# A change to a kernel

A Trainium2 kernel in Tile. Each change is traced through the code before it is run; then its result is given, and at the end why.

## The inputs

From the reference program:

~~~python
kernel_name = 'mk_seq_preln_d1_jaxref_r8_549cf1'
_drawn_inputs = setup_inputs
def setup_inputs(seed: int=0):
    np.random.seed(seed)
    _w = jnp.asarray
    def _L0_attn_setup():
        import jax, jax.numpy as jnp
        import numpy as np
        EPS = 1e-05
        HEADS = 16
        DIM_HEAD = 64
        SCALE = DIM_HEAD ** (-0.5)
        def _layernorm(x, g, b):
            mu = jnp.mean(x, axis=-1, keepdims=True)
            var = jnp.var(x, axis=-1, keepdims=True)
            return (x - mu) * jax.lax.rsqrt(var + EPS) * g + b
        key = jax.random.key(seed)
        ks = jax.random.split(key, 4)
        b, n, dim = (2, 256, 128)
        inner = HEADS * DIM_HEAD
        x = jax.random.normal(ks[0], (b, n, dim), dtype=jnp.float32)
        Wq = jax.random.normal(ks[1], (dim, inner), dtype=jnp.float32) * dim ** (-0.5)
        Wkv = jax.random.normal(ks[2], (dim, 2 * DIM_HEAD), dtype=jnp.float32) * dim ** (-0.5)
        Wo = jax.random.normal(ks[3], (inner, dim), dtype=jnp.float32) * inner ** (-0.5)
        return {'x': x, 'ln1_g': jnp.ones((dim,), jnp.float32), 'ln1_b': jnp.zeros((dim,), jnp.float32), 'Wq': Wq, 'Wkv': Wkv, 'Wo': Wo, 'ln2_g': jnp.ones((dim,), jnp.float32), 'ln2_b': jnp.zeros((dim,), jnp.float32)}
    _L0_attn_in = _L0_attn_setup()
    def _L0_ffn_setup():
        import jax, jax.numpy as jnp
        import numpy as np
        H = 128
        F = 512
        E = 8
        TOP_K = 2
        B, S = (1, 256)
        key = jax.random.key(seed)
        k0, k1, k2, k3 = jax.random.split(key, 4)
        hidden_states = jax.random.normal(k0, (B, S, H), dtype=jnp.float32)
        gate_w = jax.random.normal(k1, (E, H), dtype=jnp.float32) * 0.02
        gate_up_w = jax.random.normal(k2, (E, 2 * F, H), dtype=jnp.float32) * 0.02
        down_w = jax.random.normal(k3, (E, H, F), dtype=jnp.float32) * 0.02
        return {'hidden_states': hidden_states, 'gate_w': gate_w, 'gate_up_w': gate_up_w, 'down_w': down_w}
    _L0_ffn_in = _L0_ffn_setup()
    _d = {'L0_attn_x': _L0_attn_in['x'], 'L0_attn_ln1_g': _L0_attn_in['ln1_g'], 'L0_attn_ln1_b': _L0_attn_in['ln1_b'], 'L0_attn_Wq': _L0_attn_in['Wq'], 'L0_attn_Wkv': _L0_attn_in['Wkv'], 'L0_attn_Wo': _L0_attn_in['Wo'], 'L0_attn_ln2_g': _L0_attn_in['ln2_g'], 'L0_attn_ln2_b': _L0_attn_in['ln2_b'], 'L0_ffn_gate_w': _L0_ffn_in['gate_w'], 'L0_ffn_gate_up_w': _L0_ffn_in['gate_up_w'], 'L0_ffn_down_w': _L0_ffn_in['down_w']}
    _x0 = _d['L0_attn_x']
    _d['L0_attn_x'] = jax.random.normal(jax.random.fold_in(jax.random.key(seed), 1), (4, 512, 128), dtype=_x0.dtype)
    del _x0
    return _d
def setup_inputs(seed=0):
    import zlib
    import numpy as np
    out = dict(_drawn_inputs(seed))
    spreads = {'L0_attn_ln1_g': (1.0, 0.2),
     'L0_attn_ln1_b': (0.0, 0.1),
     'L0_attn_ln2_g': (1.0, 0.2),
     'L0_attn_ln2_b': (0.0, 0.1)}
    factors = {'L0_ffn_gate_w': 8.0, 'L0_ffn_gate_up_w': 8.0, 'L0_ffn_down_w': 8.0}
    for name, (base, spread) in spreads.items():
        noise = np.random.default_rng([zlib.crc32(name.encode()), seed]).standard_normal(out[name].shape)
        drawn = base * np.exp(spread * noise) if base else spread * noise
        out[name] = jnp.asarray(drawn.astype(out[name].dtype))
    for name, factor in factors.items():
        out[name] = (out[name] * factor).astype(out[name].dtype)
    return out
~~~

## The kernel

This version passes the check below.

~~~python
from contextlib import ExitStack
import concourse.bass as bass
import concourse.tile as tile
from concourse import mybir
from concourse.masks import make_identity
from concourse._compat import with_exitstack
F32 = mybir.dt.float32
I32 = mybir.dt.int32
U32 = mybir.dt.uint32
AF = mybir.ActivationFunctionType
ALU = mybir.AluOpType
AX = mybir.AxisListType
EPS = 1e-05
HEADS = 16
DH = 64
SCALE = DH ** (-0.5)
TURN = 3
TOP_K = 2
WIDE = 256
ROW = 144
NONE = 8192
@with_exitstack
def tile_attention_then_moe(
    ctx: ExitStack,
    tc: tile.TileContext,
    x: bass.AP,
    g1: bass.AP,
    b1: bass.AP,
    wq: bass.AP,
    wkv: bass.AP,
    wo: bass.AP,
    g2: bass.AP,
    b2: bass.AP,
    gate_t: bass.AP,
    gu_t: bass.AP,
    down_t: bass.AP,
    out: bass.AP,
):
    nc = tc.nc
    P = 128
    B, S, D = x.shape
    NT = S // P
    NP = HEADS // 2
    E, F2 = gu_t.shape[1:]
    F = F2 // 2
    NF = F // P
    const = ctx.enter_context(tc.tile_pool(name="const", bufs=1))
    p2 = ctx.enter_context(tc.tile_pool(name="p2", bufs=2))
    p1 = ctx.enter_context(tc.tile_pool(name="p1", bufs=1))
    once = ctx.enter_context(tc.tile_pool(name="once", bufs=1))
    p5 = ctx.enter_context(tc.tile_pool(name="p5", bufs=5))
    p3 = ctx.enter_context(tc.tile_pool(name="p3", bufs=3))
    small = ctx.enter_context(tc.tile_pool(name="small", bufs=4))
    ps_sc = ctx.enter_context(tc.tile_pool(name="ps_sc", bufs=2, space=bass.MemoryType.PSUM))
    ps_tp = ctx.enter_context(tc.tile_pool(name="ps_tp", bufs=3, space=bass.MemoryType.PSUM))
    ps_av = ctx.enter_context(tc.tile_pool(name="ps_av", bufs=1, space=bass.MemoryType.PSUM))
    N = B * S
    NCH = WIDE // P
    GROUPS = [(b, range(NT)) for b in range(B - 1)]
    GROUPS += [(B - 1, range(NT - 1)), (B - 1, range(NT - 1, NT))]
    FULL = []
    n = 0
    for b, ts in GROUPS:
        n += len(ts) * P * TOP_K
        FULL.append(max(0, (n - E * (WIDE - 1) + WIDE - 1) // WIDE))
    STARTS = [0] + FULL[:-1]
    TILES = STARTS[-1] + (n - STARTS[-1] * WIDE + E * (WIDE - 1)) // WIDE
    STARTS.append(TILES)
    spare = E * N
    dram = ctx.enter_context(tc.tile_pool(name="dram", bufs=1, space=bass.MemoryType.DRAM))
    slots = dram.tile([E * N + WIDE, ROW], F32, tag="slots", name="slots")
    parts = dram.tile([TOP_K * N, D], F32, tag="parts", name="parts")
    xs = []
    for b in range(B):
        xb = const.tile([P, NT, D], F32, tag=f"x{b}", name=f"x{b}")
        nc.sync.dma_start(xb, x[b].rearrange("(p c) d -> p c d", p=P))
        xs.append(xb)
    g1_sb = const.tile([P, 1], F32, tag="g1", name="g1_sb")
    b1_sb = const.tile([P, 1], F32, tag="b1", name="b1_sb")
    nc.scalar.dma_start(g1_sb, g1.rearrange("(p o) -> p o", o=1))
    nc.scalar.dma_start(b1_sb, b1.rearrange("(p o) -> p o", o=1))
    wkk = const.tile([P, 2, DH], F32, tag="wkk", name="wkk")
    wv = const.tile([P, DH], F32, tag="wv", name="wv")
    for j in range(2):
        nc.scalar.dma_start(wkk[:, j, :], wkv[:, 0:DH])
    nc.scalar.dma_start(wv, wkv[:, DH : 2 * DH])
    wq_sb = const.tile([P, NP, P], F32, tag="wq", name="wq_sb")
    nc.scalar.dma_start(wq_sb, wq.rearrange("d (c i) -> d c i", i=P))
    wo_sb = const.tile([P, NP, D], F32, tag="wo", name="wo_sb")
    nc.sync.dma_start(wo_sb, wo.rearrange("(c p) d -> p c d", p=P))
    g2_sb = const.tile([P, D], F32, tag="g2", name="g2_sb")
    b2_sb = const.tile([P, D], F32, tag="b2", name="b2_sb")
    nc.sync.dma_start(g2_sb, g2.partition_broadcast(P))
    nc.sync.dma_start(b2_sb, b2.partition_broadcast(P))
    gate_sb = const.tile([P, E], F32, tag="gate", name="gate_sb")
    nc.sync.dma_start(gate_sb, gate_t)
    ident = const.tile([P, P], F32, tag="ident", name="ident")
    make_identity(nc, ident)
    neg_half = const.tile([P, NT], F32, tag="neg_half", name="neg_half")
    nc.gpsimd.memset(neg_half, -0.5)
    rank = const.tile([P, NT, E], F32, tag="rank", name="rank")
    for e in range(E):
        nc.gpsimd.memset(rank[:, :, e : e + 1], float(E - e))
    below = const.tile([P, 2, P], F32, tag="below", name="below")
    nc.gpsimd.memset(below, 1.0)
    nc.gpsimd.affine_select(
        below[:, 0, :], below[:, 0, :], [[1, P]], ALU.is_gt, 0.0, base=0, channel_multiplier=-1
    )
    def numbers(what, shape, pattern, base=0, channel=0):
        t = const.tile(shape, F32, tag=what, name=what)
        nc.gpsimd.iota(
            t, pattern, base=base, channel_multiplier=channel, allow_small_or_imprecise_dtypes=True
        )
        return t
    token = numbers("token", [P, B, NT], [[TOP_K * S, B], [1, NT]], base=-NONE, channel=TOP_K * NT)
    first = numbers("first", [P, E], [[N, E]])
    expert = numbers("expert", [P, E], [[1, E]])
    tile_no = numbers("tile_no", [P, TILES], [[1, TILES]])
    tile_at = numbers("tile_at", [P, TILES], [[WIDE, TILES]], base=-spare)
    full = numbers("full", [P, N // WIDE + 1], [[WIDE, N // WIDE + 1]])
    upto = const.tile([P, E, E], F32, tag="upto", name="upto")
    nc.gpsimd.memset(upto, 1.0)
    nc.gpsimd.affine_select(
        upto, upto, [[1, E], [-1, E]], ALU.is_ge, 0.0, base=0, channel_multiplier=0
    )
    free = const.tile([P, E], F32, tag="free", name="free")
    nc.gpsimd.tensor_copy(free, first)
    taken = const.tile([P, E], F32, tag="taken", name="taken")
    nc.gpsimd.tensor_copy(taken, first)
    gap = const.tile([1, 1], F32, tag="gap", name="gap")
    PER = 10
    assert (E * N + WIDE) % (PER * P) == 0
    blank = const.tile([P, PER, ROW], F32, tag="blank", name="blank")
    nc.gpsimd.memset(blank, 0.0)
    for g in range(0, (E * N + WIDE) // P, PER):
        nc.sync.dma_start(
            slots[g * P : (g + PER) * P, :].rearrange("(g p) d -> p g d", p=P), blank
        )
    def normalize(dst, src, tag):
        n = src.shape[1]
        st = small.tile([P, n, 6], F32, tag="st", name=f"st_{tag}")
        mv = small.tile([P, n, 2], F32, tag="mv", name=f"mv_{tag}")
        for c in range(n):
            nc.vector.bn_stats(st[:, c, :], src[:, c, :])
        yield
        for c in range(n):
            nc.vector.bn_aggr(mv[:, c, :], st[:, c, :])
        ve = small.tile([P, n], F32, tag="ve", name=f"ve_{tag}")
        nc.vector.tensor_scalar_add(ve, mv[:, :, 1], EPS)
        rstd = small.tile([P, n], F32, tag="rstd", name=f"rstd_{tag}")
        nc.gpsimd.tensor_tensor(rstd, ve, neg_half[:, 0:n], ALU.pow)
        yield
        for c in range(n):
            nc.gpsimd.tensor_scalar(
                dst[:, c, :], src[:, c, :], mv[:, c, 0:1], rstd[:, c : c + 1],
                ALU.subtract, ALU.mult,
            )
        yield
    def apart(others, scatter):
        for other in others + (read if others is filled else []):
            tc.declare_no_dep(scatter.ins, other.ins, reason="each token's rows are its own")
        others.append(scatter)
        nc.gpsimd.memset(gap, 0.0)
    def follow(ins, scatters):
        for scatter in scatters:
            tc.add_manual_dep(
                ins.ins, scatter.ins.name,
                mybir.DependencyInfo(mybir.DependencyClass.Sync, mybir.DependencyReason.DATA),
                reason="reads what was scattered",
            )
    def project(b):
        y = p2.tile([P, NT, D], F32, tag="ln", name=f"y_{b}")
        yield from normalize(y, xs[b], f"a{b}")
        xn = p2.tile([P, NT, D], F32, tag="ln", name=f"xn_{b}")
        yield from normalize(xn, y, f"b{b}")
        yield
        tp = ps_tp.tile([P, NT, P], F32, tag="tp", name=f"tp_x_{b}")
        for c in range(NT):
            nc.tensor.transpose(tp[:, c, :], xn[:, c, :], ident)
        xnT = p1.tile([P, NT, P], F32, tag="xnT", name=f"xnT_{b}")
        nc.vector.tensor_scalar(xnT, tp, g1_sb, b1_sb, ALU.mult, ALU.add)
        xnT_flat = xnT.rearrange("p c t -> p (c t)")
        yield
        kp = ps_tp.tile([P, S], F32, tag="tp", name=f"kp_{b}")
        nc.tensor.matmul(kp, wkk.rearrange("p j d -> p (j d)"), xnT_flat, start=True, stop=True)
        kT = p2.tile([P, S], F32, tag="kT", name=f"kT_{b}")
        nc.scalar.copy(kT, kp)
        yield
        vp = ps_tp.tile([P, NT, DH], F32, tag="tp", name=f"vp_{b}")
        for c in range(NT):
            nc.tensor.matmul(vp[:, c, :], xnT[:, c, :], wv, start=True, stop=True)
        v = p2.tile([P, NT, DH], F32, tag="v", name=f"v_{b}")
        nc.vector.tensor_copy(v, vp)
        yield
        qT = p2.tile([P, NP, S], F32, tag="qT", name=f"qT_{b}")
        for c in range(NP):
            qp = ps_tp.tile([P, S], F32, tag="tp", name=f"qp_{b}_{c}")
            nc.tensor.matmul(qp, wq_sb[:, c, :], xnT_flat, start=True, stop=True)
            nc.scalar.mul(qT[:, c, :], qp, SCALE)
            if c == NP - 1:
                qkv[b] = qT, kT, v
            yield
    def scores(b, p, t):
        qT, kT, _ = qkv[b]
        sc = ps_sc.tile([P, 2, S], F32, tag="sc", name=f"sc_{b}_{p}_{t}")
        for j in range(2):
            half = slice(j * DH, (j + 1) * DH)
            nc.tensor.matmul(
                sc[:, j, :], qT[half, p, t * P : (t + 1) * P], kT[half, :], start=True, stop=True
            )
        return sc
    def weigh(b, p, t, sc):
        nmax = small.tile([P, 2], F32, tag="nmax", bufs=6, name=f"nmax_{b}_{p}_{t}")
        nc.vector.tensor_reduce(nmax, sc, AX.X, ALU.max, negate=True)
        ex = p5.tile([P, 2, S], F32, tag="ex", name=f"ex_{b}_{p}_{t}")
        den = small.tile([P, 2], F32, tag="den", bufs=6, name=f"den_{b}_{p}_{t}")
        for j in range(2):
            nc.scalar.activation(
                ex[:, j, :], sc[:, j, :], AF.Exp, bias=nmax[:, j : j + 1],
                accum_out=den[:, j : j + 1],
            )
        return ex, den
    def divide(b, p, t, ex, den):
        rden = small.tile([P, 2], F32, tag="rden", bufs=6, name=f"rden_{b}_{p}_{t}")
        nc.vector.reciprocal(rden, den)
        nc.gpsimd.tensor_scalar_mul(ex[:, 0, :], ex[:, 0, :], rden[:, 0:1])
        nc.vector.tensor_scalar_mul(ex[:, 1, :], ex[:, 1, :], rden[:, 1:2])
    def turn(b, p, t, i, ex, exT):
        for j in range(2):
            tp = ps_tp.tile([P, NT, P], F32, tag="tp", name=f"tp_{b}_{p}_{t}_{j}")
            for c in range(NT):
                nc.tensor.transpose(tp[:, c, :], ex[:, j, c * P : (c + 1) * P], ident)
            at = exT[:, j, :, i * P : (i + 1) * P]
            if j == 0:
                nc.scalar.copy(at, tp)
            else:
                nc.vector.tensor_copy(at, tp)
    def values(g, p, exT, oT):
        b, ts = GROUPS[g]
        n = len(ts)
        v = qkv[b][2]
        if n > 1:
            av = ps_av.tile([P, n * P], F32, tag="av", name=f"av_{g}_{p}")
        else:
            av = ps_tp.tile([P, P], F32, tag="tp", name=f"av_{g}_{p}")
        for c in range(NT):
            if c * n // NT != (c - 1) * n // NT and c > 0:
                yield
            for j in range(2):
                nc.tensor.matmul(
                    av[j * DH : (j + 1) * DH, :], v[:, c, :], exT[:, j, c, :],
                    start=(c == 0), stop=(c == NT - 1),
                )
        nc.scalar.copy(oT[:, p, :], av)
        if p == NP - 1:
            others.append(output(g, oT))
        yield
    def output(g, oT):
        n = len(GROUPS[g][1])
        y = p1.tile([P, n, D], F32, tag="y", name=f"y_at_{g}")
        for i in range(n):
            yp = ps_tp.tile([P, D], F32, tag="tp", name=f"yp_{g}_{i}")
            for c in range(NP):
                nc.tensor.matmul(
                    yp, oT[:, c, i * P : (i + 1) * P], wo_sb[:, c, :],
                    start=(c == 0), stop=(c == NP - 1),
                )
            nc.scalar.copy(y[:, i, :], yp)
            yield
        yield from between(g, y)
        yield
        yield from route(g, *hs.pop(g))
        yield from plan(g)
    def advance(rows):
        while rows:
            if next(rows[0], rows) is not rows:
                return
            rows.pop(0)
    def attention():
        steps = [
            (g, b, p, t, i) for g, (b, ts) in enumerate(GROUPS)
            for p in range(NP) for i, t in enumerate(ts)
        ]
        begin = {}
        for i, (g, b, p, t, _) in enumerate(steps):
            begin.setdefault(b, i)
        held, exTs, oTs, rows, aheads, n = {}, {}, {}, [], [], NT
        tiles = experts()
        for _ in project(0):
            pass
        for i in range(len(steps) + TURN + 2):
            if i < len(steps):
                _, b, p, t, _ = steps[i]
                held[i] = [scores(b, p, t)]
            else:
                next(tiles)
            if 0 <= i - TURN < len(steps):
                g, b, p, t, at = steps[i - TURN]
                n = len(GROUPS[g][1])
                while n == 1 and rows:
                    advance(rows)
                if at == 0:
                    exTs[g, p] = p2.tile([P, 2, NT, n * P], F32, tag="exT", name=f"exT_{g}_{p}")
                turn(b, p, t, at, held.pop(i - TURN)[0], exTs[g, p])
            advance(rows)
            if 0 <= i - TURN < len(steps) and at == n - 1:
                if p == 0:
                    oTs[g] = p1.tile([P, NP, n * P], F32, tag="oT" if n > 1 else "oT1", name=f"oT_{g}")
                rows.append(values(g, p, exTs.pop((g, p)), oTs[g]))
            if i < len(steps):
                _, b, p, t, _ = steps[i]
                held[i] = weigh(b, p, t, *held[i])
            if 0 <= i - 1 < len(steps):
                divide(*steps[i - 1][1:4], *held[i - 1])
            for b in range(1, B):
                if i == begin[b - 1] + NT:
                    aheads.append(project(b))
            for _ in range(2 if i >= len(steps) - NP else 1):
                advance(others)
            advance(aheads)
        for _ in tiles:
            for _ in range(2):
                advance(others)
    def between(g, y):
        b, ts = GROUPS[g]
        n = len(ts)
        xg = xs[b][:, ts[0] : ts[-1] + 1, :]
        yn = p2.tile([P, n, D], F32, tag="ln2", name=f"yn_{g}")
        yield from normalize(yn, y, f"c{g}")
        nc.gpsimd.tensor_tensor(yn, yn, g2_sb.unsqueeze(1).to_broadcast([P, n, D]), ALU.mult)
        nc.gpsimd.tensor_tensor(yn, yn, b2_sb.unsqueeze(1).to_broadcast([P, n, D]), ALU.add)
        yield
        nc.gpsimd.tensor_tensor(xg, xg, yn, ALU.add)
        yield
        hn = p2.tile([P, n, ROW], F32, tag="hn", name=f"hn_{g}")
        yield from normalize(hn[:, :, 0:D], xg, f"d{g}")
        yield
        tp = ps_tp.tile([P, n, P], F32, tag="tp", name=f"tp_h_{g}")
        for c in range(n):
            nc.tensor.transpose(tp[:, c, :], hn[:, c, 0:D], ident)
        hT = p1.tile([P, n, P], F32, tag="hT", name=f"hT_{g}")
        nc.vector.tensor_copy(hT, tp)
        hs[g] = hn, hT
    def route(g, hn, hT):
        b, ts = GROUPS[g]
        n = len(ts)
        def t1(what):
            return small.tile([P, n], F32, tag=what, name=f"{what}_{g}")
        def t8(what):
            return small.tile([P, n, E], F32, tag=what, name=f"{what}_{g}")
        def wide(a):
            return a.unsqueeze(2).to_broadcast([P, n, E])
        hits = small.tile([P, TOP_K, n, E], F32, tag="hits", bufs=2, name=f"hits_{g}")
        def first_largest(a, what, hit):
            m, eq, r = t1("m_" + what), t8("eq_" + what), t1("r_" + what)
            nc.vector.tensor_reduce(m, a, AX.X, ALU.max)
            nc.vector.tensor_tensor(eq, a, wide(m), ALU.is_equal)
            nc.vector.tensor_tensor(eq, eq, rank[:, 0:n, :], ALU.mult)
            nc.vector.tensor_reduce(r, eq, AX.X, ALU.max)
            nc.vector.tensor_tensor(hit, eq, wide(r), ALU.is_equal)
        lp = ps_tp.tile([P, n, E], F32, tag="tp", name=f"lp_{g}")
        for c in range(n):
            nc.tensor.matmul(lp[:, c, :], hT[:, c, :], gate_sb, start=True, stop=True)
        yield
        lmax, lg, pr, ssum, rsum = t1("lmax"), t8("lg"), t8("pr"), t1("ssum"), t1("rsum")
        nc.vector.tensor_reduce(lmax, lp, AX.X, ALU.max)
        nc.vector.tensor_tensor(lg, lp, wide(lmax), ALU.subtract)
        nc.scalar.activation(pr, lg, AF.Exp)
        nc.vector.tensor_reduce(ssum, pr, AX.X, ALU.add)
        nc.vector.reciprocal(rsum, ssum)
        nc.vector.tensor_tensor(pr, pr, wide(rsum), ALU.mult)
        yield
        first_largest(pr, "a", hits[:, 0])
        yield
        rest = t8("rest")
        nc.vector.scalar_tensor_tensor(rest, hits[:, 0], -2.0, pr, ALU.mult, ALU.add)
        first_largest(rest, "b", hits[:, 1])
        yield
        top = t8("top")
        nc.vector.tensor_tensor(top, hits[:, 0], hits[:, 1], ALU.add)
        yield
        cp = ps_tp.tile([P, 2, n, E], F32, tag="tp", name=f"cp_{g}")
        for i in range(2):
            nc.tensor.matmul(cp[:, i], below[:, i, :], top, start=True, stop=True)
        yield
        won, tsum, trec = t8("won"), t1("tsum"), t1("trec")
        nc.vector.tensor_tensor(won, top, pr, ALU.mult)
        nc.vector.tensor_reduce(tsum, won, AX.X, ALU.add)
        nc.vector.reciprocal(trec, tsum)
        nc.vector.tensor_tensor(hn[:, :, D : D + E], won, wide(trec), ALU.mult)
        nc.vector.tensor_tensor(top, top, wide(token[:, b, ts[0] : ts[-1] + 1]), ALU.mult)
        nc.vector.scalar_tensor_tensor(
            hn[:, :, D + E :], hits[:, 1], float(NT), top, ALU.mult, ALU.add
        )
        yield
        at = t8("at")
        for c in range(n):
            nc.vector.tensor_tensor(at[:, c, :], free, cp[:, 0, c, :], ALU.add)
            nc.vector.tensor_tensor(free, free, cp[:, 1, c, :], ALU.add)
        nc.vector.tensor_tensor(
            hits, hits, at.unsqueeze(1).to_broadcast([P, TOP_K, n, E]), ALU.mult
        )
        slot = small.tile([P, TOP_K, n], F32, tag="slot", bufs=2, name=f"slot_{g}")
        nc.vector.tensor_reduce(slot, hits, AX.X, ALU.add)
        index = small.tile([P, TOP_K, n], U32, tag="index", bufs=2, name=f"index_{g}")
        nc.vector.tensor_copy(index, slot)
        for c in range(n):
            yield
            for k in range(TOP_K):
                apart(filled, nc.gpsimd.indirect_dma_start(
                    slots, bass.IndirectOffsetOnAxis(ap=index[:, k, c : c + 1], axis=0),
                    hn[:, c, :], None,
                ))
    def plan(g):
        T = STARTS[g + 1] - STARTS[g]
        if T == 0:
            return
        last = g == len(GROUPS) - 1
        def t8(what, n):
            return once.tile([P, n, E], F32, tag=what, name=f"{what}_{g}")
        def t1(what):
            return once.tile([P, E], F32, tag=what, name=f"{what}_{g}")
        def over(a, n):
            return a.unsqueeze(1).to_broadcast([P, n, E])
        def across(a, n):
            return a.unsqueeze(2).to_broadcast([P, a.shape[1], n])
        count = t1("count")
        nc.vector.tensor_tensor(count, free, taken, ALU.subtract)
        more = once.tile([P, E, N // WIDE], F32, tag="more", name=f"more_{g}")
        nc.vector.tensor_tensor(
            more, across(count, N // WIDE),
            full[:, 0 if last else 1 :][:, 0 : N // WIDE].unsqueeze(1).to_broadcast(
                [P, E, N // WIDE]
            ), ALU.is_gt if last else ALU.is_ge,
        )
        need = t1("need")
        nc.vector.tensor_reduce(need, more, AX.X, ALU.add)
        sums = t8("sums", E)
        nc.vector.tensor_tensor(sums, over(need, E), upto, ALU.mult)
        ends = t1("ends")
        nc.vector.tensor_reduce(ends, sums, AX.X, ALU.add)
        yield
        begins = t1("begins")
        nc.vector.tensor_tensor(begins, ends, need, ALU.subtract)
        mine = const.tile([P, T, E], F32, tag=f"mine{g}", name=f"mine_{g}")
        past = t8("past", T)
        no = tile_no[:, 0:T]
        nc.vector.tensor_tensor(mine, across(no, E), over(begins, T), ALU.is_ge)
        nc.vector.tensor_tensor(past, across(no, E), over(ends, T), ALU.is_ge)
        nc.vector.tensor_tensor(mine, mine, past, ALU.subtract)
        yield
        shift = t1("shift")
        nc.vector.scalar_tensor_tensor(shift, begins, -float(WIDE), taken, ALU.mult, ALU.add)
        which = once.tile([P, 2, T], F32, tag="which", name=f"which_{g}")
        nc.vector.tensor_tensor(past, mine, over(expert, T), ALU.mult)
        nc.vector.tensor_reduce(which[:, 0, :], past, AX.X, ALU.add)
        yield
        where = t8("where", T)
        nc.vector.tensor_tensor(where, across(tile_at[:, 0:T], E), over(shift, T), ALU.add)
        nc.vector.tensor_tensor(where, where, mine, ALU.mult)
        nc.vector.tensor_reduce(which[:, 1, :], where, AX.X, ALU.add)
        nc.vector.tensor_scalar_add(which[:, 1, :], which[:, 1, :], float(spare))
        table = const.tile([P, 2, T], I32, tag=f"table{g}", name=f"table_{g}")
        nc.vector.tensor_copy(table, which)
        if not last:
            tiles = t1("tiles")
            nc.vector.tensor_reduce(tiles, mine.rearrange("p t e -> p e t"), AX.X, ALU.add)
            nc.vector.scalar_tensor_tensor(taken, tiles, float(WIDE), taken, ALU.mult, ALU.add)
        for t in range(T):
            plans[STARTS[g] + t] = (
                mine[:, t : t + 1, :], table[0:1, 0, t : t + 1], table[0:1, 1, t : t + 1],
                list(filled),
            )
    def experts():
        GF = S // WIDE
        def value(at, most):
            return nc.values_load(
                at, engines=[mybir.EngineType.SP], min_val=0, max_val=most,
                skip_runtime_bounds_check_because="plan() bounds it: a tile is of an expert or spare",
            )
        got = {}
        def load(t):
            while t not in plans:
                assert others
                advance(others)
            mine, e_at, slot_at, scatters = plans[t]
            e = value(e_at, E - 1)
            at = value(slot_at, spare)
            gu = p2.tile([P, F2], F32, tag="gu", name=f"gu_{t}")
            dn = p2.tile([P, NF, D], F32, tag="down", name=f"down_{t}")
            xt = p3.tile([P, NCH, ROW], F32, tag="xt", name=f"xt_{t}")
            def weights():
                nc.sync.dma_start(gu, gu_t[:, bass.ds(e, 1), :].rearrange("p o f -> p (o f)"))
                nc.sync.dma_start(dn, down_t[:, bass.ds(e, 1)].rearrange("p o f d -> p (o f) d"))
            if t in STARTS:
                weights()
            rows = nc.sync.dma_start(
                xt, slots[bass.ds(at, WIDE), :].rearrange("(c p) d -> p c d", p=P)
            )
            follow(rows, scatters)
            for scatter in filled[len(scatters) :]:
                tc.declare_no_dep(rows.ins, scatter.ins, reason="to slots that no tile has yet")
            read.append(rows)
            if t not in STARTS:
                weights()
            got[t] = xt, gu, dn
        def prepare(t):
            xt, gu, dn = got[t]
            tp = ps_tp.tile([P, NCH, P], F32, tag="tp", name=f"tp_e_{t}")
            for c in range(NCH):
                nc.tensor.transpose(tp[:, c, :], xt[:, c, 0:D], ident)
            xT = p2.tile([P, NCH * P], F32, tag="xeT", name=f"xeT_{t}")
            nc.scalar.copy(xT, tp.rearrange("p c t -> p (c t)"))
            of = small.tile([P, NCH, 2, E], F32, tag="of", name=f"of_{t}")
            nc.vector.tensor_tensor(
                of, xt[:, :, D:].rearrange("p c (i e) -> p c i e", i=2),
                plans[t][0].unsqueeze(1).to_broadcast([P, NCH, 2, E]), ALU.mult,
            )
            w = small.tile([P, NCH, 2], F32, tag="w", name=f"w_{t}")
            nc.vector.tensor_reduce(w, of, AX.X, ALU.add)
            row = small.tile([P, NCH], U32, tag="row", name=f"row_{t}")
            nc.vector.tensor_scalar_add(row, w[:, :, 1], float(NONE))
            act = p2.tile([P, NF, WIDE], F32, tag="act", name=f"act_{t}")
            got[t] = xT, gu, dn, w, row, act
        def up(t, f0):
            xT, gu, act = got[t][0], got[t][1], got[t][5]
            ps = ps_sc.tile([P, 2, GF, WIDE], F32, tag="sc", name=f"gu_{t}_{f0}")
            for g in range(GF):
                for j in range(2):
                    at = j * F + (f0 + g) * P
                    nc.tensor.matmul(
                        ps[:, j, g, :], gu[:, at : at + P], xT, start=True, stop=True
                    )
            ge = p3.tile([P, GF, WIDE], F32, tag="ge", name=f"ge_{t}_{f0}")
            nc.scalar.activation(ge, ps[:, 0], AF.Gelu)
            nc.vector.tensor_tensor(act[:, f0 : f0 + GF, :], ge, ps[:, 1], ALU.mult)
        def down(t):
            _, _, dn, w, row, act = got.pop(t)
            ps = ps_tp.tile([P, NCH, D], F32, tag="tp", name=f"dn_{t}")
            for c in range(NCH):
                for f in range(NF):
                    nc.tensor.matmul(
                        ps[:, c, :], act[:, f, c * P : (c + 1) * P], dn[:, f, :],
                        start=(f == 0), stop=(f == NF - 1),
                    )
            y = p3.tile([P, NCH, D], F32, tag="ye", name=f"ye_{t}")
            nc.vector.tensor_tensor(
                y, ps, w[:, :, 0:1].to_broadcast([P, NCH, D]), ALU.mult
            )
            for c in range(NCH):
                apart(added, nc.gpsimd.indirect_dma_start(
                    parts, bass.IndirectOffsetOnAxis(ap=row[:, c : c + 1], axis=0),
                    y[:, c, :], None, bounds_check=TOP_K * N - 1, oob_is_err=False,
                ))
        load(0)
        load(1)
        prepare(0)
        for t in range(TILES):
            up(t, 0)
            yield
            if t > 0:
                down(t - 1)
                if t + 1 < TILES:
                    load(t + 1)
                yield
            if t + 1 < TILES:
                prepare(t + 1)
            for f0 in range(GF, NF, GF):
                up(t, f0)
                yield
        down(TILES - 1)
        both = parts.rearrange("(b p r) d -> b p r d", b=B, p=P)
        yy = p2.tile([P, B, TOP_K * NT, D], F32, tag="qT", name="yy")
        for b in range(B):
            follow(nc.sync.dma_start(yy[:, b], both[b]), added)
        for b in range(B):
            for k in range(TOP_K):
                nc.vector.tensor_tensor(
                    xs[b], xs[b], yy[:, b, k * NT : (k + 1) * NT], ALU.add
                )
            nc.scalar.dma_start(out[b].rearrange("(p c) d -> p c d", p=P), xs[b])
    hs, qkv, plans, others = {}, {}, {}, []
    filled, added = [], []
    read = []
    with tc.manual_schedule():
        attention()
_OUT = ((4, 512, 128), "float32")
def kernel(**inputs):
    import numpy as _np
    import concourse.bacc as _bacc
    import concourse.tile as _tile
    from concourse import mybir as _mybir
    from concourse.bass_utils import run_bass_kernel_spmd as _run
    def given(name):
        return _np.asarray(inputs["L0_" + name])
    gate_up, down = given("ffn_gate_up_w"), given("ffn_down_w")
    E, D, F = down.shape
    laid = {
        "x": given("attn_x"),
        "ln1_g": given("attn_ln1_g"),
        "ln1_b": given("attn_ln1_b"),
        "wq": given("attn_Wq"),
        "wkv": given("attn_Wkv"),
        "wo": given("attn_Wo"),
        "ln2_g": given("attn_ln2_g"),
        "ln2_b": given("attn_ln2_b"),
        "gate_t": given("ffn_gate_w").T,
        "gate_up_t": gate_up.transpose(2, 0, 1),
        "down_t": down.transpose(0, 2, 1).reshape(E, F // 128, 128, D).transpose(2, 0, 1, 3),
    }
    nc = _bacc.Bacc("TRN2", target_bir_lowering=False, num_devices=1)
    arrays, args = {}, []
    for name, a in laid.items():
        a = _np.ascontiguousarray(a)
        arrays[f"in_{name}_dram"] = a
        args.append(nc.dram_tensor(f"in_{name}_dram", a.shape, _mybir.dt.from_np(a.dtype), kind="ExternalInput").ap())
    args.append(nc.dram_tensor("out_0_dram", _OUT[0], _mybir.dt.from_np(_np.dtype(_OUT[1])), kind="ExternalOutput").ap())
    with _tile.TileContext(nc) as tc:
        tile_attention_then_moe(tc, *args)
    r = _run(nc, [arrays], core_ids=[0])
    return r.results[0]["out_0_dram"]
~~~

## The check

Each version is built for the chip and then run in the instruction-level simulator with its race detector on. The run must end, and the outputs must be finite and agree with the reference within bounds. A version can fail by a data race, a semaphore race, a deadlock, NaN or inf, wrong values, a read of memory that it has not written, or a refusal by the build. The simulator fills memory that was never written with NaN and refuses most reads of bytes that still belong to an earlier tile. Tile gives a tile its slot at its first write; tiles of one tag take their slots in the order in which the code first writes them, while other ready work may be reordered; a deadlock over slots is found when the kernel is built.

## Change 1, to the kernel above

~~~diff
--- before.py
+++ after.py
@@ -14,7 +14,9 @@
 HEADS = 16
 DH = 64
 SCALE = DH ** (-0.5)
-TURN = 3
+TURN = 5
+PE, MORE_PE, MORE = (True, False), (True, True), (False, True)
+REST = (False, False)
 TOP_K = 2
 WIDE = 256
 ROW = 144
@@ -48,7 +50,8 @@
     p2 = ctx.enter_context(tc.tile_pool(name="p2", bufs=2))
     p1 = ctx.enter_context(tc.tile_pool(name="p1", bufs=1))
     once = ctx.enter_context(tc.tile_pool(name="once", bufs=1))
-    p5 = ctx.enter_context(tc.tile_pool(name="p5", bufs=5))
+    p6 = ctx.enter_context(tc.tile_pool(name="p6", bufs=7))
+    p11 = ctx.enter_context(tc.tile_pool(name="p11", bufs=11))
     p3 = ctx.enter_context(tc.tile_pool(name="p3", bufs=3))
     small = ctx.enter_context(tc.tile_pool(name="small", bufs=4))
     ps_sc = ctx.enter_context(tc.tile_pool(name="ps_sc", bufs=2, space=bass.MemoryType.PSUM))
@@ -57,7 +60,7 @@
     N = B * S
     NCH = WIDE // P
     GROUPS = [(b, range(NT)) for b in range(B - 1)]
-    GROUPS += [(B - 1, range(NT - 1)), (B - 1, range(NT - 1, NT))]
+    GROUPS += [(B - 1, range(NT // 2)), (B - 1, range(NT // 2, NT))]
     FULL = []
     n = 0
     for b, ts in GROUPS:
@@ -130,32 +133,36 @@
     gap = const.tile([1, 1], F32, tag="gap", name="gap")
     PER = 10
     assert (E * N + WIDE) % (PER * P) == 0
-    blank = const.tile([P, PER, ROW], F32, tag="blank", name="blank")
+    blank = p2.tile([P, PER, ROW], F32, tag="qT", name="blank")
     nc.gpsimd.memset(blank, 0.0)
     for g in range(0, (E * N + WIDE) // P, PER):
         nc.sync.dma_start(
             slots[g * P : (g + PER) * P, :].rearrange("(g p) d -> p g d", p=P), blank
         )
-    def normalize(dst, src, tag):
+    def normalize(dst, src, tag, twice=False, apply=nc.gpsimd):
         n = src.shape[1]
         st = small.tile([P, n, 6], F32, tag="st", name=f"st_{tag}")
         mv = small.tile([P, n, 2], F32, tag="mv", name=f"mv_{tag}")
         for c in range(n):
             nc.vector.bn_stats(st[:, c, :], src[:, c, :])
-        yield
+        yield MORE
         for c in range(n):
             nc.vector.bn_aggr(mv[:, c, :], st[:, c, :])
         ve = small.tile([P, n], F32, tag="ve", name=f"ve_{tag}")
-        nc.vector.tensor_scalar_add(ve, mv[:, :, 1], EPS)
+        if twice:
+            nc.vector.tensor_scalar(ve, mv[:, :, 1], 1.0 + EPS, EPS * EPS, ALU.mult, ALU.add)
+        else:
+            nc.vector.tensor_scalar_add(ve, mv[:, :, 1], EPS)
         rstd = small.tile([P, n], F32, tag="rstd", name=f"rstd_{tag}")
         nc.gpsimd.tensor_tensor(rstd, ve, neg_half[:, 0:n], ALU.pow)
-        yield
+        yield MORE
         for c in range(n):
-            nc.gpsimd.tensor_scalar(
+            if c > 0 and c % 2 == 0:
+                yield MORE
+            apply.tensor_scalar(
                 dst[:, c, :], src[:, c, :], mv[:, c, 0:1], rstd[:, c : c + 1],
                 ALU.subtract, ALU.mult,
             )
-        yield
     def apart(others, scatter):
         for other in others + (read if others is filled else []):
             tc.declare_no_dep(scatter.ins, other.ins, reason="each token's rows are its own")
@@ -169,37 +176,38 @@
                 reason="reads what was scattered",
             )
     def project(b):
-        y = p2.tile([P, NT, D], F32, tag="ln", name=f"y_{b}")
-        yield from normalize(y, xs[b], f"a{b}")
         xn = p2.tile([P, NT, D], F32, tag="ln", name=f"xn_{b}")
-        yield from normalize(xn, y, f"b{b}")
-        yield
+        yield from normalize(
+            xn, xs[b], f"a{b}", twice=True, apply=nc.gpsimd if b > 0 else nc.vector
+        )
+        yield PE
         tp = ps_tp.tile([P, NT, P], F32, tag="tp", name=f"tp_x_{b}")
         for c in range(NT):
             nc.tensor.transpose(tp[:, c, :], xn[:, c, :], ident)
         xnT = p1.tile([P, NT, P], F32, tag="xnT", name=f"xnT_{b}")
         nc.vector.tensor_scalar(xnT, tp, g1_sb, b1_sb, ALU.mult, ALU.add)
         xnT_flat = xnT.rearrange("p c t -> p (c t)")
-        yield
+        yield PE
         kp = ps_tp.tile([P, S], F32, tag="tp", name=f"kp_{b}")
         nc.tensor.matmul(kp, wkk.rearrange("p j d -> p (j d)"), xnT_flat, start=True, stop=True)
         kT = p2.tile([P, S], F32, tag="kT", name=f"kT_{b}")
-        nc.scalar.copy(kT, kp)
-        yield
-        vp = ps_tp.tile([P, NT, DH], F32, tag="tp", name=f"vp_{b}")
-        for c in range(NT):
-            nc.tensor.matmul(vp[:, c, :], xnT[:, c, :], wv, start=True, stop=True)
+        nc.vector.tensor_copy(kT, kp)
         v = p2.tile([P, NT, DH], F32, tag="v", name=f"v_{b}")
-        nc.vector.tensor_copy(v, vp)
-        yield
         qT = p2.tile([P, NP, S], F32, tag="qT", name=f"qT_{b}")
+        if b > 0:
+            yield PE
         for c in range(NP):
             qp = ps_tp.tile([P, S], F32, tag="tp", name=f"qp_{b}_{c}")
             nc.tensor.matmul(qp, wq_sb[:, c, :], xnT_flat, start=True, stop=True)
             nc.scalar.mul(qT[:, c, :], qp, SCALE)
-            if c == NP - 1:
-                qkv[b] = qT, kT, v
-            yield
+            qkv[b] = qT, kT, v
+            yield PE
+            if c == 0:
+                vp = ps_tp.tile([P, NT, DH], F32, tag="tp", name=f"vp_{b}")
+                for t in range(NT):
+                    nc.tensor.matmul(vp[:, t, :], xnT[:, t, :], wv, start=True, stop=True)
+                nc.vector.tensor_copy(v, vp)
+                yield PE
     def scores(b, p, t):
         qT, kT, _ = qkv[b]
         sc = ps_sc.tile([P, 2, S], F32, tag="sc", name=f"sc_{b}_{p}_{t}")
@@ -209,10 +217,12 @@
                 sc[:, j, :], qT[half, p, t * P : (t + 1) * P], kT[half, :], start=True, stop=True
             )
         return sc
-    def weigh(b, p, t, sc):
+    def largest(b, p, t, sc):
         nmax = small.tile([P, 2], F32, tag="nmax", bufs=6, name=f"nmax_{b}_{p}_{t}")
         nc.vector.tensor_reduce(nmax, sc, AX.X, ALU.max, negate=True)
-        ex = p5.tile([P, 2, S], F32, tag="ex", name=f"ex_{b}_{p}_{t}")
+        return sc, nmax
+    def weigh(b, p, t, sc, nmax):
+        ex = p6.tile([P, 2, S], F32, tag="ex", name=f"ex_{b}_{p}_{t}")
         den = small.tile([P, 2], F32, tag="den", bufs=6, name=f"den_{b}_{p}_{t}")
         for j in range(2):
             nc.scalar.activation(
@@ -239,10 +249,7 @@
         b, ts = GROUPS[g]
         n = len(ts)
         v = qkv[b][2]
-        if n > 1:
-            av = ps_av.tile([P, n * P], F32, tag="av", name=f"av_{g}_{p}")
-        else:
-            av = ps_tp.tile([P, P], F32, tag="tp", name=f"av_{g}_{p}")
+        av = ps_av.tile([P, n * P], F32, tag="av", name=f"av_{g}_{p}")
         for c in range(NT):
             if c * n // NT != (c - 1) * n // NT and c > 0:
                 yield
@@ -251,96 +258,127 @@
                     av[j * DH : (j + 1) * DH, :], v[:, c, :], exT[:, j, c, :],
                     start=(c == 0), stop=(c == NT - 1),
                 )
-        nc.scalar.copy(oT[:, p, :], av)
+        oT[p] = p11.tile([P, n * P], F32, tag="oT", name=f"oT_{g}_{p}")
+        nc.scalar.copy(oT[p], av)
         if p == NP - 1:
-            others.append(output(g, oT))
+            others.append([output(g, oT), PE])
         yield
     def output(g, oT):
         n = len(GROUPS[g][1])
-        y = p1.tile([P, n, D], F32, tag="y", name=f"y_at_{g}")
+        y = p2.tile([P, n, D], F32, tag="y", name=f"y_at_{g}")
         for i in range(n):
             yp = ps_tp.tile([P, D], F32, tag="tp", name=f"yp_{g}_{i}")
             for c in range(NP):
                 nc.tensor.matmul(
-                    yp, oT[:, c, i * P : (i + 1) * P], wo_sb[:, c, :],
+                    yp, oT[c][:, i * P : (i + 1) * P], wo_sb[:, c, :],
                     start=(c == 0), stop=(c == NP - 1),
                 )
             nc.scalar.copy(y[:, i, :], yp)
-            yield
+            yield MORE_PE if i < n - 1 else REST
         yield from between(g, y)
-        yield
         yield from route(g, *hs.pop(g))
-        yield from plan(g)
-    def advance(rows):
-        while rows:
-            if next(rows[0], rows) is not rows:
-                return
-            rows.pop(0)
+    def advance(queue, on_pe=None, most=1):
+        for row in list(queue):
+            while on_pe is None or row[1][0] == on_pe:
+                try:
+                    row[1] = next(row[0]) or REST
+                except StopIteration:
+                    queue.remove(row)
+                    break
+                most -= 1
+                if most == 0 or not row[1][1]:
+                    return
     def attention():
         steps = [
             (g, b, p, t, i) for g, (b, ts) in enumerate(GROUPS)
             for p in range(NP) for i, t in enumerate(ts)
         ]
+        end = len(steps)
         begin = {}
         for i, (g, b, p, t, _) in enumerate(steps):
             begin.setdefault(b, i)
         held, exTs, oTs, rows, aheads, n = {}, {}, {}, [], [], NT
         tiles = experts()
-        for _ in project(0):
-            pass
-        for i in range(len(steps) + TURN + 2):
-            if i < len(steps):
-                _, b, p, t, _ = steps[i]
-                held[i] = [scores(b, p, t)]
+        aheads.append([project(0), REST])
+        while 0 not in qkv:
+            advance(aheads)
+        def score(i):
+            _, b, p, t, _ = steps[i]
+            held[i] = largest(b, p, t, scores(b, p, t))
+        def softmax(i):
+            held[i] = weigh(*steps[i][1:4], *held[i])
+        def pieces(on_pe):
+            if i >= end:
+                advance(others)
+            else:
+                advance(others, on_pe, 1 if i < begin[B - 1] else 2)
+                advance(aheads, on_pe)
+        for i in range(0, end + TURN, 2):
+            for b in range(1, B):
+                if i == begin[b - 1]:
+                    aheads.append([project(b), REST])
+            if i in (end - 4, end - 2):
+                next(tiles)
+            if i < end:
+                score(i)
             else:
                 next(tiles)
-            if 0 <= i - TURN < len(steps):
-                g, b, p, t, at = steps[i - TURN]
+            pieces(True)
+            for s in (i - TURN, i - TURN + 1):
+                if not 0 <= s < end:
+                    continue
+                g, b, p, t, at = steps[s]
                 n = len(GROUPS[g][1])
-                while n == 1 and rows:
-                    advance(rows)
                 if at == 0:
                     exTs[g, p] = p2.tile([P, 2, NT, n * P], F32, tag="exT", name=f"exT_{g}_{p}")
-                turn(b, p, t, at, held.pop(i - TURN)[0], exTs[g, p])
+                turn(b, p, t, at, held.pop(s)[0], exTs[g, p])
+                if at == n - 1:
+                    oT = oTs.setdefault(g, [None] * NP)
+                    rows.append([values(g, p, exTs.pop((g, p)), oT), REST, n])
+            if i < end:
+                softmax(i)
+            if 0 < i <= end:
+                divide(*steps[i - 1][1:4], *held[i - 1])
+            pieces(False)
+            if i < end:
+                score(i + 1)
+                softmax(i + 1)
+            else:
+                next(tiles)
             advance(rows)
-            if 0 <= i - TURN < len(steps) and at == n - 1:
-                if p == 0:
-                    oTs[g] = p1.tile([P, NP, n * P], F32, tag="oT" if n > 1 else "oT1", name=f"oT_{g}")
-                rows.append(values(g, p, exTs.pop((g, p)), oTs[g]))
-            if i < len(steps):
-                _, b, p, t, _ = steps[i]
-                held[i] = weigh(b, p, t, *held[i])
-            if 0 <= i - 1 < len(steps):
-                divide(*steps[i - 1][1:4], *held[i - 1])
-            for b in range(1, B):
-                if i == begin[b - 1] + NT:
-                    aheads.append(project(b))
-            for _ in range(2 if i >= len(steps) - NP else 1):
-                advance(others)
-            advance(aheads)
+            advance(rows)
+            while rows and rows[0][2] > n:
+                advance(rows)
+            if i < end:
+                divide(*steps[i][1:4], *held[i])
+            pieces(False)
+        while rows:
+            advance(rows)
         for _ in tiles:
-            for _ in range(2):
-                advance(others)
+            advance(others, None, 3)
     def between(g, y):
         b, ts = GROUPS[g]
         n = len(ts)
         xg = xs[b][:, ts[0] : ts[-1] + 1, :]
         yn = p2.tile([P, n, D], F32, tag="ln2", name=f"yn_{g}")
         yield from normalize(yn, y, f"c{g}")
+        yield MORE
         nc.gpsimd.tensor_tensor(yn, yn, g2_sb.unsqueeze(1).to_broadcast([P, n, D]), ALU.mult)
+        yield MORE
         nc.gpsimd.tensor_tensor(yn, yn, b2_sb.unsqueeze(1).to_broadcast([P, n, D]), ALU.add)
-        yield
+        yield MORE
         nc.gpsimd.tensor_tensor(xg, xg, yn, ALU.add)
         yield
         hn = p2.tile([P, n, ROW], F32, tag="hn", name=f"hn_{g}")
         yield from normalize(hn[:, :, 0:D], xg, f"d{g}")
-        yield
+        yield PE
         tp = ps_tp.tile([P, n, P], F32, tag="tp", name=f"tp_h_{g}")
         for c in range(n):
             nc.tensor.transpose(tp[:, c, :], hn[:, c, 0:D], ident)
         hT = p1.tile([P, n, P], F32, tag="hT", name=f"hT_{g}")
         nc.vector.tensor_copy(hT, tp)
         hs[g] = hn, hT
+        yield PE
     def route(g, hn, hT):
         b, ts = GROUPS[g]
         n = len(ts)
@@ -366,23 +404,37 @@
         nc.vector.tensor_reduce(lmax, lp, AX.X, ALU.max)
         nc.vector.tensor_tensor(lg, lp, wide(lmax), ALU.subtract)
         nc.scalar.activation(pr, lg, AF.Exp)
+        yield
         nc.vector.tensor_reduce(ssum, pr, AX.X, ALU.add)
         nc.vector.reciprocal(rsum, ssum)
         nc.vector.tensor_tensor(pr, pr, wide(rsum), ALU.mult)
-        yield
+        yield MORE
         first_largest(pr, "a", hits[:, 0])
-        yield
+        yield MORE
         rest = t8("rest")
         nc.vector.scalar_tensor_tensor(rest, hits[:, 0], -2.0, pr, ALU.mult, ALU.add)
         first_largest(rest, "b", hits[:, 1])
-        yield
         top = t8("top")
         nc.vector.tensor_tensor(top, hits[:, 0], hits[:, 1], ALU.add)
-        yield
+        yield PE
         cp = ps_tp.tile([P, 2, n, E], F32, tag="tp", name=f"cp_{g}")
         for i in range(2):
             nc.tensor.matmul(cp[:, i], below[:, i, :], top, start=True, stop=True)
         yield
+        at = t8("at")
+        for c in range(n):
+            nc.vector.tensor_tensor(at[:, c, :], free, cp[:, 0, c, :], ALU.add)
+            nc.vector.tensor_tensor(free, free, cp[:, 1, c, :], ALU.add)
+        yield MORE
+        hit_at = small.tile([P, TOP_K, n, E], F32, tag="hit_at", bufs=2, name=f"hit_at_{g}")
+        nc.vector.tensor_tensor(
+            hit_at, hits, at.unsqueeze(1).to_broadcast([P, TOP_K, n, E]), ALU.mult
+        )
+        slot = small.tile([P, TOP_K, n], F32, tag="slot", bufs=2, name=f"slot_{g}")
+        nc.vector.tensor_reduce(slot, hit_at, AX.X, ALU.add)
+        index = small.tile([P, TOP_K, n], U32, tag="index", bufs=2, name=f"index_{g}")
+        nc.vector.tensor_copy(index, slot)
+        yield MORE
         won, tsum, trec = t8("won"), t1("tsum"), t1("trec")
         nc.vector.tensor_tensor(won, top, pr, ALU.mult)
         nc.vector.tensor_reduce(tsum, won, AX.X, ALU.add)
@@ -392,25 +444,18 @@
         nc.vector.scalar_tensor_tensor(
             hn[:, :, D + E :], hits[:, 1], float(NT), top, ALU.mult, ALU.add
         )
-        yield
-        at = t8("at")
+        planning = plan(g)
         for c in range(n):
-            nc.vector.tensor_tensor(at[:, c, :], free, cp[:, 0, c, :], ALU.add)
-            nc.vector.tensor_tensor(free, free, cp[:, 1, c, :], ALU.add)
-        nc.vector.tensor_tensor(
-            hits, hits, at.unsqueeze(1).to_broadcast([P, TOP_K, n, E]), ALU.mult
-        )
-        slot = small.tile([P, TOP_K, n], F32, tag="slot", bufs=2, name=f"slot_{g}")
-        nc.vector.tensor_reduce(slot, hits, AX.X, ALU.add)
-        index = small.tile([P, TOP_K, n], U32, tag="index", bufs=2, name=f"index_{g}")
-        nc.vector.tensor_copy(index, slot)
-        for c in range(n):
-            yield
             for k in range(TOP_K):
+                yield MORE if c + k > 0 else REST
                 apart(filled, nc.gpsimd.indirect_dma_start(
                     slots, bass.IndirectOffsetOnAxis(ap=index[:, k, c : c + 1], axis=0),
                     hn[:, c, :], None,
                 ))
+                if c * TOP_K + k < 4:
+                    next(planning, None)
+        for _ in planning:
+            pass
     def plan(g):
         T = STARTS[g + 1] - STARTS[g]
         if T == 0:
@@ -466,6 +511,7 @@
             tiles = t1("tiles")
             nc.vector.tensor_reduce(tiles, mine.rearrange("p t e -> p e t"), AX.X, ALU.add)
             nc.vector.scalar_tensor_tensor(taken, tiles, float(WIDE), taken, ALU.mult, ALU.add)
+        yield
         for t in range(T):
             plans[STARTS[g] + t] = (
                 mine[:, t : t + 1, :], table[0:1, 0, t : t + 1], table[0:1, 1, t : t + 1],
@@ -554,7 +600,9 @@
                 ))
         load(0)
         load(1)
+        yield
         prepare(0)
+        yield
         for t in range(TILES):
             up(t, 0)
             yield
~~~

### Trace

1. Hunks in order.
- Constants: `TURN` 3→5; the pairs `PE, MORE_PE, MORE, REST`.
- Pools: `p5` gives way to `p6` (7 bufs, tag ex) and `p11` (11 bufs, tag oT).
- `GROUPS`: the last batch splits 2+2 instead of 3+1.
- `blank` moves to tag qT of p2.
- `normalize`: `twice`, `apply`, finer yields.
- `project`: one normalization, kT copied on VectorE, `qkv[b]` set after the first qT chunk, v after it.
- `scores`/`largest`/`weigh` split; `values` writes per-pair oT tiles; y moves to p2.
- `advance` and `attention` rewritten, two steps a trip.
- `route`: index made before the weights, `hit_at` new, `plan` interleaved with the scatters; `plan` and `experts` gain yields.

2. Do the tile counts still hold? n runs 1024, 2048, 3072, 3584, 4096, so `FULL` is 0, 1, 5, 7, 9 and `STARTS` is [0,0,1,5,7,23]. TILES = 7 + (4096−1792+2040)//256 = 7+16 = 23. The last plan has T=16, and its worst rounding is covered by the 2040 term. Earlier plans take only full tiles, of which at least `FULL` exist. Counts agree.

3. SBUF. The limit is about 208 KiB a partition in the Trainium skill's SBUF page. In bytes, with 32-byte rounding:
- const 21664 (x 8192, wq and wo 8192, the rest small).
- p2 2×55552 = 111104: ln, kT, y, ln2, down 2048 each; v, xeT 1024; qT, exT 16384; hn 2304; gu, act 4096.
- p1 4096; once 1856; p6 7×4096 = 28672; p11 11×2048 = 22528; p3 12672; small 8512.
- Sum 211104, leaving about 1,700. Tight, but it fits. `blank` is 5760 bytes, below a qT slot, and `yy` equals one at 16384.

4. PSUM: sc is 2 banks × 2, tp 3, av 1: eight. The narrower av still takes one bank, and its two halves sit in different quadrants.

5. Is `twice` correct? Normalizing twice scales by 1/sqrt(v+e) and then by 1/sqrt(v/(v+e)+e), whose product is 1/sqrt(v(1+e)+e²). The code computes `1.0 + EPS` and `EPS * EPS` exactly so, and the mean is unchanged. `apply` on VectorE takes two fp32 [P,1] scalars, which share a dtype as that engine requires.

6. `qkv[b]` is set while seven qT chunks and v are unwritten. Is any read emitted first? For b=0 the row is parked on PE after c=0. Trip i=0 emits v, i=2 c=1, i=4 c=2, up to i=14 c=7. Score for pair p comes at i=4p: p=1 at 4, p=2 at 8, p=7 at 28. Each chunk precedes its score. `values(0,0)` is appended at i=8, after v.
 For b=1: its four non-PE pieces run at i=0 and 2, then it waits behind row 0, which ends at i=16. tp 16, kp 18, c0 20, v 22, c7 at 36; its pair 0 is scored at 32, pair 5 at 52. b=2: tp 38, c0 42, v 44. b=3: tp 68, c0 72, v 74, scores from 96. Every write comes first.

7. Slots reused across batches. xnT has one slot: xnT_1 is written at 16, after xnT_0's last read at 14. qT_2 (i=42) follows the scores of batch 0. v_2 at 44 replaces v_0, whose last reader `values(0,7)` is appended at i=36 and finishes at 38; v_3 at 74 follows `values(1,7)` at 70. No cycle.

8. The ex tiles. Before `softmax(i)` steps i−5 and i−4 have been turned, so about five tiles live out of seven. `divide` of an odd step falls in the next trip and of an even step in its own, both before the turn. At i=128 the condition `0 < i <= end` divides step 127. The last trip, i=132, turns 127; 128 is skipped.

9. exT has two slots. With n=4, values take four pieces and two are advanced a trip, while a pair takes two trips. exT(0,2) is first written at i=12, after `values(0,0)` ended at 10. At the change to n=2 (i=100, s=95 and 96) `while rows and rows[0][2] > n` drains `values(2,7)`. Then exT(3,1) at 102 and exT(3,2) at 104 each follow the reader they replace, as n=2 values take two pieces. av is single, and each row copies it before the next row starts.

10. oT: eleven slots, eight held by a finished group. Could the fourth tile of the next group be written before `output` reads? output(0) is appended at 38; its four yp pieces fall at 40, 42, 44, 46. oT(1,3) comes at 54. For output(2), appended at 100, yp runs two a trip at 102 and 104; oT(3,3) comes at 108. No deadlock there.

11. `advance` may pass over a parked row. Can a later group overtake in `free`, `taken` or the `once` tiles? output(1) runs from 72: cp at 96, scatters at 98 and 100. output(2): yp 102–104, cp 116, scatters 118–120. output(3) is appended at 116 and gets only PE pieces while output(2) still has non-PE ones, then its statistics at 120. From i=128 `on_pe` is None, so the front row goes first; output(4) comes last. `free` is updated in group order.

12. `plan` has four yields, and the first four scatters each step it; for n=2 that is all four. The closing `for _ in planning` registers `plans` after every scatter, so `list(filled)` covers the group. Stage one reads `free` after its own group's update. `hits` is no longer overwritten, and `hits[:, 1]` is later read raw with `float(NT)`, as needed. The weights in hn are written before the scatter that sends them.

13. Experts start at i=124: load(0) and load(1) need plans of groups 1 and 2, registered by about 122. Eight nexts through i=132 reach up(2,0), with load(2) from group 2. The first `up` is at 128, after the last softmax was emitted at 126. Later loads 5 and 7 drive output(3) and output(4), the latter queued by `while rows`, so `assert others` holds. Scatters declared independent of a read go to slots past full tiles; the final plan follows all scatters.

14. lp and cp are held across a yield, each one tp slot; other tp tiles are read where they are written, so the third slot keeps turning.

15. Nothing followed to a failure. The riskiest new access is the early read of qT and v, closed by `yield PE` advancing one chunk a trip against four steps a pair; next is the SBUF margin of about 1,700 bytes. The forecast is a pass.

Verdict before the run: it passes the check (chance of passing: 85 in 100).

### Result

The version passed the check.

## Why change 1 passed

A near version deadlocked:

~~~text
DeadlockException: Deadlock detected!
Tile gu_2_4852 (needed by I-4856, InstDMACopy from kernel.py::534) is waiting for a slot of tag 'gu' of pool 'p2' (bufs=2); all of that tag's slots are held by gu_0_4403, gu_1_4517.
Tile exT_4_6_4718 (needed by I-4724, InstTensorCopy from kernel.py::244) is waiting for a slot of tag 'exT' of pool 'p2' (bufs=2); all of that tag's slots are held by exT_4_4_4550, exT_4_5_4638.
Tile tp_e_1_4740 (needed by I-4741, InstMatmult from kernel.py::552) is waiting for a slot of tag 'tp' of pool 'ps_tp' (bufs=3); all of that tag's slots are held by tp_3_6_2_0_4719, tp_3_6_2_1_4725, tp_h_3_4735.
[cut]
~~~

From that version to this one (the hunks that bear on the fault; 12 others are left out):

~~~diff
--- before.py
+++ after.py
@@ -298,7 +298,7 @@
         for i, (g, b, p, t, _) in enumerate(steps):
             begin.setdefault(b, i)
-        held, exTs, oTs, rows, aheads = {}, {}, {}, [], []
+        held, exTs, oTs, rows, aheads, n = {}, {}, {}, [], [], NT
         tiles = experts()
-        aheads.append([project(0), None])
+        aheads.append([project(0), REST])
         while 0 not in qkv:
             advance(aheads)
@@ -332,10 +335,10 @@
                 if at == n - 1:
                     oT = oTs.setdefault(g, [None] * NP)
-                    rows.append([values(g, p, exTs.pop((g, p)), oT), None])
+                    rows.append([values(g, p, exTs.pop((g, p)), oT), REST, n])
             if i < end:
                 softmax(i)
             if 0 < i <= end:
                 divide(*steps[i - 1][1:4], *held[i - 1])
-            pieces("rest" if i < end else None)
+            pieces(False)
             if i < end:
                 score(i + 1)
@@ -345,7 +348,9 @@
             advance(rows)
             advance(rows)
+            while rows and rows[0][2] > n:
+                advance(rows)
             if i < end:
                 divide(*steps[i][1:4], *held[i])
-            pieces("rest" if i < end else None)
+            pieces(False)
         while rows:
             advance(rows)
~~~

The easiest break is at the switch from four-wide to two-wide groups. A four-wide `values` takes four pieces and a trip advances two. `values(2,7)` joins at i=100, the trip that also starts group 3, whose pairs come one a trip. `while rows and rows[0][2] > n` empties that backlog at 100. From then on each two-piece `values` ends in the trip that appends it, so `exT(3,2)` at 104 follows `values(3,0)` at 102.

The near version lacks those lines and stays one trip behind. By this count, at i=128 it emits the turn of pair 6 of group 4, then `tp_h_3`, then `tp_e_1`, and only then `values(4,4)`. The message fits. `exT_4_6` waits while `exT_4_4` and `exT_4_5` hold both slots. Its two source tiles and `tp_h_3` fill the three `tp` slots, and `tp_e_1` finds none. The reader that would free `exT_4_4`, likely `values(4,4)`, stands behind it on TensorE. `tp_h_3` likely waits because its VectorE copy is queued behind the turn's copy. `gu_2` is likely a consequence.

The rule comes from the message and the slot counts in the code: under `tc.manual_schedule()`, which fixes each engine's order as written, a slot's releasing reader must not stand behind an instruction on its engine that needs the blocked slots.

On a chip. No chip run of this version is shown, and a pass in the simulator leaves that open.

The trace in hindsight. The forecast was right. Step 9 decided it: it names `while rows and rows[0][2] > n` and runs the switch with trip numbers that recount correctly. It does not say that without the drain the lag persists through group 4, nor that a waiting turn holds two of the three `tp` slots; step 14 counts only lp and cp there. Step 15 names the early reads of qT and v and the SBUF margin of about 1,700 bytes as riskiest, while the near run broke at step 9's place. Step 13 is false in two details that do no harm. `output(4)` is queued inside trip i=132, by the second `advance(rows)` there, since `values(4,7)` has two pieces; `while rows` only removes the finished row. And by recount `output(3)` has already ended when load(5) is reached, so only load(7) drives a group's output. The pass settles the slot and space doubts for this build.

To carry over. When a software pipeline changes its group width, count reader pieces per trip across the switch; a reader left one trip late can stand behind PSUM users that need the slots its waiting writer holds.
